# A change to a kernel

A Trainium2 kernel in Tile for eight cores. Each change is traced through the code before it is run; then its result is given, and at the end why.

## The inputs

From the reference program:

~~~python
kernel_name = 'mk_conv_seq_d2_conv_nchw128_r2_251faa'
~~~

The reference program's inputs, by name, type and shape, before any split over the cores:

~~~text
x: bfloat16 [8, 64, 64, 64]
L0_conv_k_td: bfloat16 [9, 64, 64]
L0_conv_k_dt: bfloat16 [9, 64, 64]
L0_conv_k_lr: bfloat16 [9, 64, 64]
L0_conv_k_rl: bfloat16 [9, 64, 64]
L1_conv_w_fc1: bfloat16 [16, 64]
L1_conv_ln1_w: bfloat16 [16]
L1_conv_ln1_b: bfloat16 [16]
L1_conv_w_fc2: bfloat16 [1600, 16]
L1_conv_ln2_w: bfloat16 [64]
L1_conv_ln2_b: bfloat16 [64]
L1_conv_w_expand: bfloat16 [256, 64]
L1_conv_w_shrink: bfloat16 [64, 256]
L1_conv_grn_gamma: bfloat16 [256]
L1_conv_grn_beta: bfloat16 [256]
~~~

## The kernel

This version passes the check below.

~~~python
import contextlib
from concourse import bass, mybir
from concourse.libnrt import PhysicalAddress, get_dma_mask_from_physical, logical_to_physical_core_id
from concourse.masks import make_identity
F32 = mybir.dt.float32
BF = mybir.dt.bfloat16
ALU = mybir.AluOpType
ACT = mybir.ActivationFunctionType
AX = mybir.AxisListType
CHUNKS = [(256 * j, 256) for j in range(8)]
ORDER = """
A.0.0.0 A.0.0.1 A.0.0.2 A.0.1.0 A.0.1.1 A.0.1.2 Bz.0 A.1.0.0 A.1.0.1 A.1.0.2 A.1.1.0 A.1.1.1 A.1.1.2 Bs.0 Cz.0 Cs.0 u2.0
ve.0 A.2.0.0 Bz.1 A.2.0.1 mx.0 A.2.0.2 pw.0 A.2.1.0 Bs.1 Cz.1 A.2.1.1 Cs.1 A.2.1.2 D.0 u2.1 A.3.0.0 Bz.2 ve.1 A.3.0.1
zn.0 mx.1 A.3.0.2 pw.1 A.3.1.0 A.3.1.1 Cz.2 A.3.1.2 Bz.3 Bs.2 Cs.2 u2.2 ve.2 E.0.0 E.0.1 D.1 GE.0.0 mx.2 GE.0.1 A.4.0.0
A.4.0.1 Cz.3 A.4.0.2 Bs.3 zn.1 Cs.3 A.4.1.0 Sd.0.0.2 A.4.1.1 u2.3 pw.2 Sp.0.1.3 A.4.1.2 E.1.0 ve.3 Sa.0.0.2 Sd.0.1.3
Bz.4 Bs.4 D.2 E.1.1 Cz.4 Cs.4 H.2 GE.1.0 zn.2 mx.3 Sr.0.1.3 u2.4 pw.3 E.2.0 ve.4 GE.1.1 D.3 mx.4 Sd.1.0.0 zn.3 pw.4
E.2.1 GE.2.0 Sp.2.0.5 D.4 E.3.0 H.2 GE.2.1 E.3.1 GE.3.0 GE.3.1 Sd.1.1.0 zn.4 E.4.0 GE.4.0 Sd.2.1.0 E.4.1 Sp.3.1.5 GE.4.1
Sr.2.0.5 Sd.4.0.0 Sd.3.0.2 Sr.3.1.5 Sa.3.0.2 Sa.4.1.1
"""
def input_shard_spec():
    return {"x": (("core_a", "core_b", "hbm"), None, None, None)}
def route(src_rank, arm):
    base = arm.logical - arm.logical % 8
    s = logical_to_physical_core_id(base + src_rank, arm.node_id_4, trn_type="TRN2")
    d = logical_to_physical_core_id(base, arm.node_id_4, trn_type="TRN2")
    return get_dma_mask_from_physical(s, d), PhysicalAddress.from_phys(d, node_id=arm.node_id_4)
def kernel(tc, ins, outs):
    nc = tc.nc
    ins = {k: v[tuple(slice(None) for _ in v.shape)] for k, v in ins.items()}
    out = outs[0][tuple(slice(None) for _ in range(4))]
    x = ins["x"]
    xf = x.rearrange("b c h w -> (b c) (h w)")
    with tc.sbuf_pool(name="main", bufs=1) as P, contextlib.ExitStack() as scope:
        O = P.tile([128, 2048], BF, name="O")
        every = P.tile([128, 7 * 2048], BF, name="every")
        raw = P.tile([128, 4096], BF, name="raw")
        Y = P.tile([128, 64, 36], BF, name="Y")
        Z = P.tile([128, 68, 36], BF, name="Z")
        R = P.tile([128, 32, 64], BF, name="R")
        Q = P.tile([128, 2, 34, 36], BF, name="Q")
        W = {}
        kn = ["L0_conv_k_td", "L0_conv_k_dt", "L0_conv_k_lr", "L0_conv_k_rl"]
        for n in kn:
            W[n] = P.tile([128, 5, 128], BF, name="W" + n)
        def load_w(n, e0, e1):
            k = ins[n].rearrange("t i o -> i t o")
            w = W[n][:].rearrange("p d (e o) -> p (d e) o", e=2)
            e0.dma_start(out=w[0:64, 0:9, :], in_=k)
            e1.dma_start(out=w[64:128, 1:10, :], in_=k)
        def load_x(h0, h1, e0, e1):
            e0.dma_start(out=raw[64:128, h0 * 64:h1 * 64], in_=xf[:, h0 * 64:h1 * 64])
            e1.dma_start(out=raw[0:64, h0 * 64:h1 * 64 - 1], in_=xf[:, h0 * 64 + 1:h1 * 64])
        load_w(kn[0], nc.sync, nc.gpsimd)
        load_x(0, 8, nc.scalar, nc.sync)
        for n in kn:
            nc.vector.memset(W[n][0:64, 4, 64:128], 0.0)
            nc.vector.memset(W[n][64:128, 0, 0:64], 0.0)
        nc.vector.memset(Y[:, :, 0:2], 0.0)
        nc.vector.memset(Y[:, :, 34:36], 0.0)
        load_x(8, 64, nc.sync, nc.scalar)
        nc.gpsimd.memset(Z[:, 2:66, 0:2], 0.0)
        nc.gpsimd.memset(Z[:, 2:66, 34:36], 0.0)
        nc.gpsimd.memset(Z[:, 0:2, :], 0.0)
        nc.gpsimd.memset(Z[:, 66:68, :], 0.0)
        nc.gpsimd.memset(Q[:, :, 0, :], 0.0)
        nc.gpsimd.memset(Q[:, :, 33, :], 0.0)
        fc1 = P.tile([16, 128], BF, name="fc1")
        fst = P.tile([125, 13, 16], BF, name="fst")
        ln1 = P.tile([16, 2], BF, name="ln1")
        ln2 = P.tile([64, 2], BF, name="ln2")
        wex = P.tile([128, 2, 64], BF, name="wex")
        wsh = P.tile([64, 256], BF, name="wsh")
        grn = P.tile([128, 2, 2], BF, name="grn")
        load_w(kn[1], nc.sync, nc.sync)
        f2 = ins["L1_conv_w_fc2"]
        nc.sync.dma_start(out=fst[:, 0:12, :], in_=f2[0:1500].rearrange("(i p) r -> p i r", p=125))
        nc.sync.dma_start(out=fst[0:100, 12, :], in_=f2[1500:1600])
        nc.sync.dma_start(out=wex[:], in_=ins["L1_conv_w_expand"].rearrange("(g p) c -> p g c", p=128))
        nc.sync.dma_start(out=wsh[:], in_=ins["L1_conv_w_shrink"])
        for p in range(2):
            nc.sync.dma_start(out=fc1[:, 64 * p:64 * p + 64], in_=ins["L1_conv_w_fc1"])
        for i, n in enumerate(["L1_conv_ln1_w", "L1_conv_ln1_b"]):
            nc.sync.dma_start(out=ln1[:, i:i + 1], in_=ins[n].rearrange("(c a) -> c a", a=1))
        for i, n in enumerate(["L1_conv_ln2_w", "L1_conv_ln2_b"]):
            nc.sync.dma_start(out=ln2[:, i:i + 1], in_=ins[n].rearrange("(c a) -> c a", a=1))
        for i, n in enumerate(["L1_conv_grn_gamma", "L1_conv_grn_beta"]):
            nc.sync.dma_start(out=grn[:, i, :], in_=ins[n].rearrange("(g c) -> c g", g=2))
        for n in kn[2:]:
            load_w(n, nc.sync, nc.sync)
        ident = P.tile([128, 128], BF, name="ident")
        m32 = P.tile([128, 32], BF, name="m32")
        c16 = P.tile([16, 16], BF, name="c16")
        rep = P.tile([16, 128], BF, name="rep")
        selq = P.tile([128, 4], BF, name="selq")
        bmask = P.tile([128, 128], BF, name="bmask")
        b0m = P.tile([128, 128], BF, name="b0m")
        b1m = P.tile([128, 128], BF, name="b1m")
        ones = P.tile([128, 128], F32, name="ones")
        mhalf = P.tile([128, 8], F32, name="mhalf")
        phalf = P.tile([128, 2], F32, name="phalf")
        f1c = P.tile([128, 128], F32, name="f1c")
        lnr = P.tile([128, 2], F32, name="lnr")
        fcr = P.tile([125, 13, 128], BF, name="fcr")
        Tp = P.tile([128, 64, 7, 7], BF, name="Tp")
        F = P.tile([128, 2, 3, 3, 128], BF, name="F")
        ln2f = P.tile([64, 1], F32, name="ln2f")
        mh = P.tile([64, 2, 128], BF, name="mh")
        weS = P.tile([64, 256], BF, name="weS")
        weT = P.tile([64, 256], BF, name="weT")
        weZ = P.tile([128, 2, 2, 256], BF, name="weZ")
        wsT = P.tile([128, 2, 128], BF, name="wsT")
        be = P.tile([128, 2], F32, name="be")
        bs = P.tile([128, 1], F32, name="bs")
        gam = P.tile([128, 2], F32, name="gam")
        wsg = P.tile([128, 2, 64], BF, name="wsg")
        mean4 = P.tile([128, 128], BF, name="mean4")
        onesb = P.tile([128, 128], BF, name="onesb")
        half = P.tile([128, 1], F32, name="half")
        warm = P.tile([128, 1], BF, name="warm")
        eps = P.tile([128, 1], F32, name="eps")
        nc.gpsimd.memset(eps[:], 1e-6)
        colsum = P.tile([128, 64], F32, name="colsum")
        psum01 = P.tile([128, 1], F32, name="psum01")
        make_identity(nc, ident[:])
        nc.gpsimd.tensor_add(m32[:], ident[:, 0:32], ident[:, 32:64])
        nc.gpsimd.tensor_add(m32[:], m32[:], ident[:, 64:96])
        nc.gpsimd.tensor_add(m32[:], m32[:], ident[:, 96:128])
        nc.gpsimd.tensor_scalar(c16[:], ident[0:16, 0:16], -1.0 / 16, 1.0 / 4096, ALU.add, ALU.mult)
        for t, v in ((selq, 0.0), (bmask, 0.0), (rep, 0.0), (ones, 1.0 / 64), (mean4, 1.0 / 256), (onesb, 1.0 / 64), (half, 0.5e-6), (mhalf, -0.5), (phalf, 0.5), (f1c, 0.0), (fcr, 0.0), (Tp, 0.0), (F, 0.0), (weZ, 0.0)):
            nc.gpsimd.memset(t[:], v)
        for k in range(4):
            s = slice(32 * k, 32 * k + 32)
            nc.gpsimd.memset(selq[s, k:k + 1], 1.0 / 64)
            nc.gpsimd.memset(bmask[s, s], 1.0)
            nc.gpsimd.tensor_copy(rep[:, 32 * k:32 * k + 16], ident[0:16, 0:16])
        for h in range(2):
            nc.gpsimd.tensor_scalar(
                mh[:, h, :].rearrange("p (k c) -> p k c", c=32),
                ident[0:64, 32 * h:32 * h + 32].rearrange("p (k c) -> p k c", k=1).to_broadcast([64, 4, 32]), -1.0 / 64, None, ALU.add)
        def prep(PP):
            for k in range(4):
                nc.gpsimd.tensor_copy(fcr[:, 0:12, 32 * k:32 * k + 16], fst[:, 0:12, :])
                nc.gpsimd.tensor_copy(fcr[0:100, 12, 32 * k:32 * k + 16], fst[0:100, 12, :])
                yield
            t1 = PP.tile([128, 512], F32, name="t1", tag="t")
            nc.tensor.matmul(t1[:, 0:16], fc1[:], c16[:], start=True, stop=True)
            for k in range(4):
                nc.scalar.copy(f1c[:, 32 * k:32 * k + 16], t1[:, 0:16])
            yield
            t1b = PP.tile([128, 512], F32, name="t1b", tag="t")
            nc.tensor.matmul(t1b[:, 0:2], rep[:], ln1[:], start=True, stop=True)
            nc.scalar.copy(lnr[:], t1b[:, 0:2])
            yield
            nc.gpsimd.tensor_scalar(b0m[:], bmask[:], lnr[:, 0:1], None, ALU.mult)
            nc.gpsimd.tensor_scalar(b1m[:], bmask[:], lnr[:, 1:2], None, ALU.mult)
            yield
            for k in range(4):
                tt = PP.tile([128, 512], F32, name="tt", tag="t")
                blocks = range(4 * k, min(4 * k + 4, 13))
                for j in blocks:
                    rows = 125 if j < 12 else 100
                    nc.tensor.matmul(tt[:, 125 * (j - 4 * k):125 * (j - 4 * k) + rows], fcr[0:rows, j, :], ident[0:rows, 0:rows], start=True, stop=True)
                    yield
                nch = 20 if k < 3 else 4
                nc.scalar.copy(Tp[:, 20 * k:20 * k + nch, 1:6, 1:6], tt[:, 0:25 * nch].rearrange("p (c a b) -> p c a b", a=5, b=5))
                yield
            for g in range(2):
                t2 = PP.tile([128, 512], F32, name="t2", tag="t")
                nc.tensor.matmul(t2[0:64, 0:128], wex[:, g, :], ident[:], start=True, stop=True)
                nc.scalar.copy(weT[:, 128 * g:128 * g + 128], t2[0:64, 0:128])
                yield
                t3 = PP.tile([128, 512], F32, name="t3", tag="t")
                nc.tensor.matmul(t3[:, 0:64], wsh[:, 128 * g:128 * g + 128], ident[0:64, 0:64], start=True, stop=True)
                nc.scalar.copy(wsT[:, g, 0:64], t3[:, 0:64])
                nc.scalar.copy(wsT[:, g, 64:128], t3[:, 0:64])
                yield
            nc.scalar.copy(ln2f[:], ln2[:, 0:1])
            nc.scalar.mul(weS[:], weT[:], ln2f[:])
            t4 = PP.tile([128, 512], F32, name="t4", tag="t")
            for g in range(2):
                nc.tensor.matmul(t4[:, g:g + 1], weT[:, 128 * g:128 * g + 128], ln2[:, 1:2], start=True, stop=True)
            nc.scalar.copy(be[:], t4[:, 0:2])
            nc.gpsimd.tensor_copy(gam[:], grn[:, 0, :])
            for g in range(2):
                nc.scalar.mul(wsg[:, g, :], wsT[:, g, 0:64], gam[:, g:g + 1])
            yield
            t5 = PP.tile([128, 512], F32, name="t5", tag="t")
            for g in range(2):
                nc.tensor.matmul(t5[:, 0:1], wsT[:, g, :], grn[:, 1, g:g + 1], start=(g == 0), stop=(g == 1))
            nc.scalar.copy(bs[:], t5[:, 0:1])
            yield
            for h in range(2):
                t6 = PP.tile([128, 512], F32, name="t6", tag="t")
                nc.tensor.matmul(t6[:, 0:256], mh[:, h, :], weS[:], start=True, stop=True)
                for k in range(4):
                    s = slice(32 * k, 32 * k + 32)
                    nc.scalar.copy(weZ[s, k & 1, h, :], t6[s, 0:256])
                    yield
            for k in range(4):
                ph, pw = k >> 1, k & 1
                s = slice(32 * k, 32 * k + 32)
                for dw in range(3):
                    for ow in range(2):
                        b = 2 * (dw - 1) + pw - ow + 2
                        if not 0 <= b <= 4:
                            continue
                        for h in range(2):
                            eng = nc.gpsimd.tensor_copy if h else nc.scalar.copy
                            for oh in range(2):
                                a = 2 * (0 - 1) + ph - oh + 2
                                eng(F[s, h, dw, :, 64 * oh + 32 * ow:64 * oh + 32 * ow + 32],
                                    Tp[s, 32 * h:32 * h + 32, a + 1:a + 6:2, b + 1].rearrange("p c d -> p d c"))
                        yield
            nc.scalar.activation(warm[:], ones[:, 0:1], ACT.Sqrt)
            yield
        hsq = P.tile([128, 1], BF, name="hsq")
        hv = P.tile([128, 1], F32, name="hv")
        L0 = P.tile([128, 128], BF, name="L0")
        L1 = P.tile([128, 128], BF, name="L1")
        epv = P.tile([128, 1], F32, name="epv")
        wc = P.tile([128, 2, 3, 3, 128], BF, name="wc")
        G = P.tile([128, 2, 64, 64], BF, name="G")
        ss = P.tile([128, 2, 10], F32, name="ss")
        nc.gpsimd.memset(ss[:], 0.0)
        with tc.psum_pool(name="pv", bufs=1) as PV:
            hp = PV.tile([128, 16], F32, name="hp", tag="v")
            wps = PV.tile([128, 512], F32, name="wps", tag="rp")
            def junk():
                nc.tensor.matmul(wps[:], W[kn[3]][:, 2, :], Z[:, 2:18, 2:34], start=True, stop=True)
            with tc.psum_pool(name="pscan", bufs=4) as PS, tc.psum_pool(name="pprep", bufs=2) as PP, tc.sbuf_pool(name="kscan", bufs=2) as KS:
                def keep(n, prev, reps=12):
                    nc.tensor.matmul(wps[:, 0:32 * reps], W[n][:, 2, :], prev[:, 2:34].rearrange("p (a m) -> p a m", a=1).to_broadcast([128, reps, 32]), start=True, stop=True)
                def step(n, prev, new, cur, rev, acc=None):
                    ps = PS.tile([128, 32], F32, name="ps")
                    order = list(range(5))
                    if rev:
                        order = order[::-1]
                    for i, d in enumerate(order):
                        nc.tensor.matmul(ps[:], W[n][:, d, :], prev[:, d:d + 32], start=(i == 0), stop=(i == 4))
                    keep(n, prev)
                    kw = {} if acc is None else {"accum_out": acc}
                    nc.vector.scalar_tensor_tensor(out=new, in0=ps[:], scalar=0.0, in1=cur, op0=ALU.max, op1=ALU.add, **kw)
                def rawrow(h):
                    return raw[:, h * 64:h * 64 + 64:2]
                todo = prep(PP)
                nc.vector.tensor_copy(Y[:, 0, 2:34], rawrow(0))
                k = 0
                for h in range(1, 64):
                    step(kn[0], Y[:, h - 1, :], Y[:, h, 2:34], rawrow(h), k & 1)
                    k += 1
                    if h >= 36:
                        next(todo, None)
                def rephase(h):
                    q, m = h & 1, h >> 1
                    for pw in range(2):
                        dst = Z[64 * (1 - q):64 * (1 - q) + 64, 2 + pw:66:2, 2 + m]
                        src = Y[64 * (1 - pw):64 * (1 - pw) + 64, h, 2:34]
                        if pw == q:
                            nc.scalar.copy(dst, src)
                        else:
                            nc.gpsimd.tensor_copy(dst, src)
                rephase(63)
                for h in range(62, -1, -1):
                    step(kn[1], Y[:, h + 1, :], Y[:, h, 2:34], Y[:, h, 2:34], k & 1)
                    k += 1
                    rephase(h)
                cc = scope.enter_context(tc.collective(replica_groups=[list(range(8))], shared_outs=[every[:]], sems=len(CHUNKS)))
                for w in range(1, 64):
                    step(kn[2], Z[:, 1 + w, :], Z[:, 2 + w, 2:34], Z[:, 2 + w, 2:34], k & 1)
                    k += 1
                    next(todo, None)
                for _ in todo:
                    pass
                Rv = R[:].rearrange("p (m e) w -> p e m w", e=2)
                def column(w):
                    if w >= 2:
                        j = KS.tile([128, 32], BF, name="j")
                        nc.scalar.activation(j[:], Z[:, 2 + w, 2:34], ACT.Copy, accum_out=colsum[:, w:w + 1])
                    for b in range(2):
                        for q in range(2):
                            hf = 1 - q
                            dst = Rv[64 * b:64 * b + 64, q, :, w]
                            src = Z[64 * hf:64 * hf + 64, 2 + w, 2 + 16 * b:18 + 16 * b]
                            if b == hf:
                                nc.scalar.copy(dst, src)
                            else:
                                nc.gpsimd.tensor_copy(dst, src)
                column(63)
                for w in range(62, -1, -1):
                    step(kn[3], Z[:, 3 + w, :], Z[:, 2 + w, 2:34], Z[:, 2 + w, 2:34], k & 1, colsum[:, w:w + 1] if w < 2 else None)
                    k += 1
                    if w == 1:
                        nc.vector.tensor_reduce(out=psum01[:], in_=colsum[:, 1:64], axis=AX.X, op=ALU.add)
                    if w >= 1:
                        column(w)
                    if w % 16 == 0:
                        for kb in range(4):
                            ph, pw = kb >> 1, kb & 1
                            for h in range(2):
                                s0 = 64 * (1 - ph) + 32 * h
                                nc.sync.dma_start(out=Q[32 * kb:32 * kb + 32, h, 1 + w // 2:9 + w // 2, :], in_=Z[s0:s0 + 32, 2 + w + pw:18 + w:2, :])
            ms = scope.enter_context(contextlib.ExitStack())
            ms.enter_context(tc.manual_schedule(engines={mybir.EngineType.PE, mybir.EngineType.Activation, mybir.EngineType.DVE, mybir.EngineType.Pool}))
            for i, c in enumerate((psum01[:], colsum[:, 0:1])):
                nc.tensor.matmul(hp[:, 0:1], f1c[:], c, start=(i == 0), stop=(i == 1))
            with tc.psum_pool(name="pz", bufs=2) as PZ, tc.psum_pool(name="pe", bufs=2) as PE_, tc.sbuf_pool(name="wk", bufs=4) as K:
                vp = PZ.tile([128, 2, 256], F32, name="z")
                junk()
                nc.scalar.activation(hsq[:], hp[:, 0:1], ACT.Square)
                nc.vector.tensor_scalar(L0[:], b0m[:], hp[:, 0:1], None, ALU.mult)
                nc.tensor.matmul(vp[:, 0, 0:1], onesb[:], hsq[:], start=True, stop=True)
                junk()
                nc.scalar.activation(hv[:], vp[:, 0, 0:1], ACT.Sqrt, bias=eps[:])
                nc.scalar.activation(warm[:], be[:, 0:1], ACT.Gelu)
                nc.vector.tensor_scalar(L1[:], b1m[:], hv[:], None, ALU.mult)
                parts = [(24, 8), (16, 8), (8, 8), (4, 4), (0, 4)]
                T = [{} for _ in parts]
                def A(k, h, dw):
                    q, nw = parts[k]
                    n = 32 * nw
                    t = T[k]
                    if (h, dw) == (0, 0):
                        t["z"] = PZ.tile([128, 2, 256], F32, name="z")
                    for dh in range(3):
                        nc.tensor.matmul(t["z"][:, h, 0:n].rearrange("p (w m) -> p w m", m=32), wc[:, h, dw, dh, :],
                                         Q[:, h, q + dw:q + dw + nw, 1 + dh:33 + dh], start=(dw == 0 and dh == 0), stop=(dw == 2 and dh == 2))
                def Bz(k):
                    n = 32 * parts[k][1]
                    t = T[k]
                    t["zc"] = K.tile([128, 2, 256], BF, name="zc")
                    nc.scalar.copy(t["zc"][:, :, 0:n], t["z"][:, :, 0:n])
                def Bs(k):
                    n = 32 * parts[k][1]
                    t = T[k]
                    t["sq"] = K.tile([128, 2, 256], BF, name="sq")
                    zc = t["zc"][:, :, 0:n]
                    nc.vector.tensor_mul(t["sq"][:, :, 0:n], zc, zc)
                def stat(k, i, d):
                    v = T[k]["v"]
                    for b in range(parts[k][1] // 4):
                        for h in range(2):
                            nc.tensor.matmul(v[:, i, 4 * b:4 * b + 4], d[:, h, 128 * b:128 * b + 128], selq[:], start=(h == 0), stop=(h == 1))
                def Cz(k):
                    T[k]["v"] = PV.tile([128, 2, 8], F32, name="v", tag="v")
                    stat(k, 1, T[k]["zc"])
                def Cs(k):
                    stat(k, 0, T[k]["sq"])
                def u2(k):
                    t = T[k]
                    t["u2"] = K.tile([128, 8], F32, name="u2")
                    m = parts[k][1]
                    nc.scalar.activation(t["u2"][:, 0:m], t["v"][:, 1, 0:m], ACT.Square)
                def ve(k):
                    t = T[k]
                    t["ve"] = K.tile([128, 8], F32, name="ve")
                    m = parts[k][1]
                    nc.vector.scalar_tensor_tensor(out=t["ve"][:, 0:m], in0=t["v"][:, 0, 0:m], scalar=1.0, in1=t["u2"][:, 0:m], op0=ALU.mult, op1=ALU.subtract)
                def mx(k):
                    t = T[k]
                    m = parts[k][1]
                    nc.gpsimd.tensor_scalar(t["ve"][:, 0:m], t["ve"][:, 0:m], 0.0, epv[:], ALU.max, ALU.add)
                def pw(k):
                    t = T[k]
                    m = parts[k][1]
                    t["rs"] = K.tile([128, 8], BF, name="rs")
                    nc.gpsimd.tensor_tensor(t["rs"][:, 0:m], t["ve"][:, 0:m], mhalf[:, 0:m], ALU.pow)
                def D(k):
                    t = T[k]
                    n = 32 * parts[k][1]
                    rs = t["rs"]
                    rp = PV.tile([128, 256], F32, name="rp", tag="rp")
                    for b in range(n // 128):
                        for j in range(4):
                            nc.tensor.matmul(rp[32 * j:32 * j + 32, 128 * b:128 * b + 128], rs[:, 4 * b + j:4 * b + j + 1].to_broadcast([128, 32]), ident[:], start=True, stop=True)
                    t["rp"] = rp
                def zn(k):
                    t = T[k]
                    n = 32 * parts[k][1]
                    rp = t["rp"]
                    t["zn"] = K.tile([128, 2, 256], BF, name="zn")
                    nc.vector.tensor_mul(t["zn"][:, :, 0:n], rp[:, 0:n].rearrange("p (h f) -> p h f", h=1).to_broadcast([128, 2, n]), t["zc"][:, :, 0:n])
                def E(k, g):
                    t = T[k]
                    nw = parts[k][1]
                    n = 32 * nw
                    t[g] = PE_.tile([128, 2, 512], F32, name="e", tag="e")
                    ev = t[g][:, :, 0:2 * n].rearrange("p h (m w e) -> p h e w m", e=2, w=nw)
                    for pw in range(2):
                        for h in range(2):
                            for ph in range(2):
                                s = slice(64 * ph, 64 * ph + 64)
                                nc.tensor.matmul(ev[:, ph, pw], weZ[s, pw, h, 128 * g:128 * g + 128], t["zn"][s, h, 0:n], start=(h == 0), stop=(h == 1))
                def ws(k):
                    q, nw = parts[k]
                    return slice(2 * q, 2 * q + 2 * nw)
                def GE(k, g):
                    nw = parts[k][1]
                    gv = G[:, g, :, ws(k)].rearrange("p (m e) w -> p e m w", e=2)
                    nc.scalar.activation(gv, T[k][g][:, :, 0:64 * nw].rearrange("p e (m w) -> p e m w", w=2 * nw), ACT.Gelu, bias=be[:, g:g + 1])
                def sums(k, g, m):
                    n = 2 * parts[k][1]
                    first = {0: "d", 1: "a", 2: "d", 3: "d", 4: "a", 5: "p"}[m]
                    if m in (0, 1, 5):
                        todo = [(first, slice(0, 64), k)]
                    else:
                        todo = [(first, slice(0, 32), k), ({2: "a", 3: "p", 4: "p"}[m], slice(32, 64), 5 + k)]
                    return n, {e: (hs, ss[:, g, j:j + 1]) for e, hs, j in todo}
                def Sd(k, g, m):
                    n, w = sums(k, g, m)
                    hs, acc = w["d"]
                    gw = G[:, g, hs, ws(k)]
                    jk = K.tile([128, 64, 16], BF, name="jkd")
                    nc.vector.tensor_tensor_reduce(out=jk[:, hs, 0:n], in0=gw, in1=gw, scale=1.0, scalar=0.0, op0=ALU.mult, op1=ALU.add, accum_out=acc)
                def Sa(k, g, m):
                    n, w = sums(k, g, m)
                    hs, acc = w["a"]
                    jk = K.tile([128, 64, 16], BF, name="jka")
                    nc.scalar.activation(jk[:, hs, 0:n], G[:, g, hs, ws(k)], ACT.Square, accum_out=acc)
                def Sp(k, g, m):
                    n, w = sums(k, g, m)
                    hs, acc = w["p"]
                    c = hs.stop - hs.start
                    T[k]["p", g] = K.tile([128, 1024], BF, name="jkp")
                    gw = G[:, g, hs, ws(k)]
                    nc.gpsimd.tensor_mul(T[k]["p", g][:, 0:c * n].rearrange("p (h w) -> p h w", w=n), gw, gw)
                def Sr(k, g, m):
                    n, w = sums(k, g, m)
                    hs, acc = w["p"]
                    c = (hs.stop - hs.start) * n
                    jk = K.tile([128, 1024], BF, name="jkr")
                    nc.vector.tensor_scalar(jk[:, 0:c], T[k]["p", g][:, 0:c], 1.0, None, ALU.mult, ALU.add, accum_out=acc)
                def H(k):
                    if "h" not in T[0]:
                        T[0]["h"] = PZ.tile([128, 2, 256], F32, name="z")
                    for i in range(k):
                        nc.tensor.matmul(T[0]["h"][:, 0, :], W[kn[3]][:, 2, :], Z[:, 2:10, 2:34], start=True, stop=True)
                kc = K.tile([128, 6, 384], BF, name="kc")
                kps = [None] * 6
                def kp(i, l):
                    if l == 0:
                        if i == 0:
                            e = PE_.tile([128, 2, 512], F32, name="kp", tag="e")
                            kps[0], kps[1] = e[:, 0, 0:384], e[:, 1, 0:384]
                        elif i == 2:
                            kps[i] = PZ.tile([128, 2, 256], F32, name="z")[:].rearrange("p a b -> p (a b)")[:, 0:384]
                        elif i == 3:
                            kps[i] = PE_.tile([128, 2, 512], F32, name="kp", tag="e")[:, 0, 0:384]
                        elif i > 3:
                            kps[i] = PV.tile([128, 512], F32, name="kps", tag=("rp", "v")[i - 4])[:, 0:384]
                    nc.tensor.matmul(kps[i], (L0, L1)[l][:], F[:, i // 3, i % 3].rearrange("p a b -> p (a b)"), start=(l == 0), stop=(l == 1))
                def mask(i, eng, src):
                    eng.tensor_mul(wc[:, i // 3, i % 3].rearrange("p a (k c) -> p (a k) c", c=32),
                                   src.rearrange("p (k c) -> p k c", c=32),
                                   m32[:].rearrange("p (k c) -> p k c", k=1).to_broadcast([128, 12, 32]))
                def direct(i):
                    mask(i, nc.vector, kps[i])
                def staged(i, eng):
                    nc.scalar.copy(kc[:, i, :], kps[i])
                    mask(i, eng, kc[:, i, :])
                for i, l in ((0, 0), (1, 0), (4, 0), (0, 1), (1, 1), (4, 1), (2, 0), (2, 1), (5, 0), (5, 1), (3, 0), (3, 1)):
                    kp(i, l)
                nc.vector.tensor_scalar(epv[:], hv[:], hv[:], 1e-6, ALU.mult, ALU.mult)
                direct(0)
                direct(1)
                staged(4, nc.gpsimd)
                staged(2, nc.vector)
                direct(3)
                staged(5, nc.vector)
                column(0)
                run = {f.__name__: f for f in (A, Bz, Bs, Cz, Cs, u2, ve, mx, pw, D, zn, E, GE, Sd, Sa, Sp, Sr, H)}
                for step_ in ORDER.split():
                    f, *args = step_.split(".")
                    run[f](*map(int, args))
                s2 = P.tile([128, 2], F32, name="s2")
                gx = P.tile([128, 2], BF, name="gx")
                rn = P.tile([128, 1], F32, name="rn")
                wg = P.tile([128, 2, 64], F32, name="wg")
                wf = P.tile([128, 2, 64], BF, name="wf")
                mp = PV.tile([128, 1], F32, name="mp", tag="v")
                nc.tensor.matmul(mp[:], ones[:], half[:], start=True, stop=False)
                H(20)
                nc.vector.tensor_reduce(out=s2[:], in_=ss[:], axis=AX.X, op=ALU.add)
                nc.gpsimd.tensor_tensor(gx[:], s2[:], phalf[:, 0:2], ALU.pow)
                for g in range(2):
                    nc.tensor.matmul(mp[:], mean4[:], gx[:, g:g + 1], start=False, stop=(g == 1))
                nc.vector.tensor_mul(wg[:], wsg[:], gx[:].rearrange("p (g a) -> p g a", a=1).to_broadcast([128, 2, 64]))
                nc.vector.reciprocal(rn[:], mp[:])
                nc.vector.scalar_tensor_tensor(out=wf[:], in0=wg[:], scalar=rn[:], in1=wsT[:, :, 0:64], op0=ALU.mult, op1=ALU.add)
        Gf = G[:].rearrange("p g h w -> p g (h w)")
        Rf = R[:].rearrange("p h w -> p (h w)")
        with tc.psum_pool(name="po", bufs=4) as PO:
            for j, (s0, n) in enumerate(CHUNKS):
                o = PO.tile([128, 512], F32, name="o")
                for b in range(2):
                    for g in range(2):
                        f0 = 2048 * b + s0
                        nc.tensor.matmul(o[64 * b:64 * b + 64, 0:n], wf[:, g, :], Gf[:, g, f0:f0 + n], start=(g == 0), stop=(g == 1))
                nc.vector.scalar_tensor_tensor(out=O[:, s0:s0 + n], in0=o[:, 0:n], scalar=bs[:], in1=Rf[:, s0:s0 + n], op0=ALU.add, op1=ALU.add)
        ms.close()
        ms.enter_context(tc.manual_schedule(engines={mybir.EngineType.SP, mybir.EngineType.Activation, mybir.EngineType.Pool}))
        of = out.rearrange("r c h w -> r c (h w)")
        for arm in tc.SwitchCoreId([mybir.EngineType.Pool, mybir.EngineType.SP, mybir.EngineType.Activation]):
            rank = arm.logical % 8
            if rank:
                mask, pa = route(rank, arm)
                for j, (s0, n) in enumerate(CHUNKS):
                    e0 = 7 * s0 + (rank - 1) * n
                    cc.remote_dma(every[:, e0:e0 + n], O[:, s0:s0 + n], remote_sem=cc.sems[j], pid=pa.pnc, routing_id=pa.rid, dma_engine_mask=mask)
            else:
                cc.wait_entry_barrier(synchronizes=[])
                inc = sum(bin(route(r, arm)[0]).count("1") for r in range(1, 8))
                for j, (s0, n) in enumerate(CHUNKS):
                    cc.wait_inc(cc.sems[j], inc, acquire=[every[:, 7 * s0:7 * (s0 + n)]])
                ob = of.rearrange("r c (b f) -> r b c f", b=2)
                def own(f0, f1, eng):
                    eng.dma_start(out=ob[0, :, :, f0:f1], in_=O[:, f0:f1])
                def others(j):
                    s0, n = CHUNKS[j]
                    for b in range(2):
                        nc.sync.dma_start(
                            out=ob[1:8, b, :, s0:s0 + n].rearrange("r c f -> c r f"),
                            in_=every[64 * b:64 * b + 64, 7 * s0:7 * (s0 + n)].rearrange("p (r f) -> p r f", r=7))
                own(0, 512, nc.scalar)
                own(512, 1280, nc.scalar)
                others(0)
                own(1280, 2048, nc.sync)
                for j in range(1, 8):
                    others(j)
~~~

## The check

Each version is built for the chip and then run in the instruction-level simulator with its race detector on. The run must end, and the outputs must be finite and agree with the reference within bounds. A version can fail by a data race, a semaphore race, a deadlock, NaN or inf, wrong values, a read of memory that it has not written, or a refusal by the build. The simulator fills memory that was never written with NaN and refuses most reads of bytes that still belong to an earlier tile. Tile gives a tile its slot at its first write; tiles of one tag take their slots in the order in which the code first writes them, while other ready work may be reordered; a deadlock over slots is found when the kernel is built.

## Change 1, to the kernel above

~~~diff
--- before.py
+++ after.py
@@ -50,8 +50,8 @@
         def load_x(h0, h1, e0, e1):
             e0.dma_start(out=raw[64:128, h0 * 64:h1 * 64], in_=xf[:, h0 * 64:h1 * 64])
             e1.dma_start(out=raw[0:64, h0 * 64:h1 * 64 - 1], in_=xf[:, h0 * 64 + 1:h1 * 64])
-        load_w(kn[0], nc.sync, nc.gpsimd)
-        load_x(0, 8, nc.scalar, nc.sync)
+        load_w(kn[0], nc.sync, nc.sync)
+        load_x(0, 8, nc.scalar, nc.scalar)
         for n in kn:
             nc.vector.memset(W[n][0:64, 4, 64:128], 0.0)
             nc.vector.memset(W[n][64:128, 0, 0:64], 0.0)
@@ -230,7 +230,7 @@
             with tc.psum_pool(name="pscan", bufs=4) as PS, tc.psum_pool(name="pprep", bufs=2) as PP, tc.sbuf_pool(name="kscan", bufs=2) as KS:
                 def keep(n, prev, reps=12):
                     nc.tensor.matmul(wps[:, 0:32 * reps], W[n][:, 2, :], prev[:, 2:34].rearrange("p (a m) -> p a m", a=1).to_broadcast([128, reps, 32]), start=True, stop=True)
-                def step(n, prev, new, cur, rev, acc=None):
+                def step(n, prev, new, cur, rev, acc=None, split=None):
                     ps = PS.tile([128, 32], F32, name="ps")
                     order = list(range(5))
                     if rev:
@@ -238,12 +238,18 @@
                     for i, d in enumerate(order):
                         nc.tensor.matmul(ps[:], W[n][:, d, :], prev[:, d:d + 32], start=(i == 0), stop=(i == 4))
                     keep(n, prev)
+                    if split is not None:
+                        for pw in range(2):
+                            s = slice(64 * (1 - pw), 64 * (1 - pw) + 64)
+                            nc.vector.scalar_tensor_tensor(out=split[pw], in0=ps[s, :], scalar=0.0, in1=cur[s, :], op0=ALU.max, op1=ALU.add)
+                        return
                     kw = {} if acc is None else {"accum_out": acc}
                     nc.vector.scalar_tensor_tensor(out=new, in0=ps[:], scalar=0.0, in1=cur, op0=ALU.max, op1=ALU.add, **kw)
                 def rawrow(h):
                     return raw[:, h * 64:h * 64 + 64:2]
                 todo = prep(PP)
-                nc.vector.tensor_copy(Y[:, 0, 2:34], rawrow(0))
+                for pw in range(2):
+                    nc.vector.tensor_copy(Y[64 * (1 - pw):64 * (1 - pw) + 64, 0, 2:34], raw[64:128, pw:64:2])
                 k = 0
                 for h in range(1, 64):
                     step(kn[0], Y[:, h - 1, :], Y[:, h, 2:34], rawrow(h), k & 1)
@@ -261,9 +267,11 @@
                             nc.gpsimd.tensor_copy(dst, src)
                 rephase(63)
                 for h in range(62, -1, -1):
-                    step(kn[1], Y[:, h + 1, :], Y[:, h, 2:34], Y[:, h, 2:34], k & 1)
+                    direct_z = [Z[64:128, 2 + pw:66:2, 2] for pw in range(2)] if h == 0 else None
+                    step(kn[1], Y[:, h + 1, :], Y[:, h, 2:34], Y[:, h, 2:34], k & 1, split=direct_z)
                     k += 1
-                    rephase(h)
+                    if h:
+                        rephase(h)
                 cc = scope.enter_context(tc.collective(replica_groups=[list(range(8))], shared_outs=[every[:]], sems=len(CHUNKS)))
                 for w in range(1, 64):
                     step(kn[2], Z[:, 1 + w, :], Z[:, 2 + w, 2:34], Z[:, 2 + w, 2:34], k & 1)
@@ -481,25 +489,39 @@
                 H(20)
                 nc.vector.tensor_reduce(out=s2[:], in_=ss[:], axis=AX.X, op=ALU.add)
                 nc.gpsimd.tensor_tensor(gx[:], s2[:], phalf[:, 0:2], ALU.pow)
-                for g in range(2):
-                    nc.tensor.matmul(mp[:], mean4[:], gx[:, g:g + 1], start=False, stop=(g == 1))
-                nc.vector.tensor_mul(wg[:], wsg[:], gx[:].rearrange("p (g a) -> p g a", a=1).to_broadcast([128, 2, 64]))
-                nc.vector.reciprocal(rn[:], mp[:])
-                nc.vector.scalar_tensor_tensor(out=wf[:], in0=wg[:], scalar=rn[:], in1=wsT[:, :, 0:64], op0=ALU.mult, op1=ALU.add)
+                def grn_tail():
+                    for g in range(2):
+                        nc.tensor.matmul(mp[:], mean4[:], gx[:, g:g + 1], start=False, stop=(g == 1))
+                    nc.vector.tensor_mul(wg[:], wsg[:], gx[:].rearrange("p (g a) -> p g a", a=1).to_broadcast([128, 2, 64]))
+                    nc.vector.reciprocal(rn[:], mp[:])
+                    nc.vector.scalar_tensor_tensor(out=wf[:], in0=wg[:], scalar=rn[:], in1=wsT[:, :, 0:64], op0=ALU.mult, op1=ALU.add)
         Gf = G[:].rearrange("p g h w -> p g (h w)")
         Rf = R[:].rearrange("p h w -> p (h w)")
-        with tc.psum_pool(name="po", bufs=4) as PO:
-            for j, (s0, n) in enumerate(CHUNKS):
-                o = PO.tile([128, 512], F32, name="o")
-                for b in range(2):
-                    for g in range(2):
+        subs = [(0, 128), (128, 128)] + [(256 * j, 256) for j in range(1, 8)]
+        with tc.psum_pool(name="po", bufs=6) as PO:
+            o = {}
+            def resid(i):
+                s0, n = subs[i]
+                o[i] = PO.tile([128, 512], F32, name="o")
+                nc.tensor.matmul(o[i][:, 0:n], ident[:], Rf[:, s0:s0 + n], start=True, stop=False)
+            grn_tail()
+            for i in range(6):
+                resid(i)
+            for i, (s0, n) in enumerate(subs):
+                if i >= 6:
+                    resid(i)
+                for g in range(2):
+                    for b in range(2):
                         f0 = 2048 * b + s0
-                        nc.tensor.matmul(o[64 * b:64 * b + 64, 0:n], wf[:, g, :], Gf[:, g, f0:f0 + n], start=(g == 0), stop=(g == 1))
-                nc.vector.scalar_tensor_tensor(out=O[:, s0:s0 + n], in0=o[:, 0:n], scalar=bs[:], in1=Rf[:, s0:s0 + n], op0=ALU.add, op1=ALU.add)
+                        nc.tensor.matmul(o[i][64 * b:64 * b + 64, 0:n], wf[:, g, :], Gf[:, g, f0:f0 + n], start=False, stop=(g == 1))
+                if i % 2:
+                    nc.scalar.activation(O[:, s0:s0 + n], o[i][:, 0:n], ACT.Identity, bias=bs[:])
+                else:
+                    nc.vector.tensor_scalar(O[:, s0:s0 + n], o[i][:, 0:n], bs[:], None, ALU.add)
         ms.close()
         ms.enter_context(tc.manual_schedule(engines={mybir.EngineType.SP, mybir.EngineType.Activation, mybir.EngineType.Pool}))
         of = out.rearrange("r c h w -> r c (h w)")
-        for arm in tc.SwitchCoreId([mybir.EngineType.Pool, mybir.EngineType.SP, mybir.EngineType.Activation]):
+        for arm in tc.SwitchCoreId([mybir.EngineType.Pool, mybir.EngineType.SP]):
             rank = arm.logical % 8
             if rank:
                 mask, pa = route(rank, arm)
@@ -512,17 +534,13 @@
                 for j, (s0, n) in enumerate(CHUNKS):
                     cc.wait_inc(cc.sems[j], inc, acquire=[every[:, 7 * s0:7 * (s0 + n)]])
                 ob = of.rearrange("r c (b f) -> r b c f", b=2)
-                def own(f0, f1, eng):
-                    eng.dma_start(out=ob[0, :, :, f0:f1], in_=O[:, f0:f1])
                 def others(j):
                     s0, n = CHUNKS[j]
                     for b in range(2):
                         nc.sync.dma_start(
                             out=ob[1:8, b, :, s0:s0 + n].rearrange("r c f -> c r f"),
                             in_=every[64 * b:64 * b + 64, 7 * s0:7 * (s0 + n)].rearrange("p (r f) -> p r f", r=7))
-                own(0, 512, nc.scalar)
-                own(512, 1280, nc.scalar)
-                others(0)
-                own(1280, 2048, nc.sync)
-                for j in range(1, 8):
+                for f0, f1 in ((0, 512), (512, 1280), (1280, 2048)):
+                    nc.sync.dma_start(out=ob[0, :, :, f0:f1], in_=O[:, f0:f1])
+                for j in range(8):
                     others(j)
~~~

### Trace

**Step 1. The hunks in order.**
- `load_w(kn[0], nc.sync, nc.sync)` and `load_x(0, 8, nc.scalar, nc.scalar)` alter only the issuing queues for W0 and raw.
- `step` gains `split`: two DVE instructions on 64-partition halves of `ps` and `cur`.
- Y row 0 is filled by two copies from `raw[64:128]`.
- At h = 0 the second scan writes `Z[64:128, 2+pw:66:2, 2]` directly and skips `rephase(0)`.
- The GRN tail becomes `grn_tail()`, called after pools PV, PZ and PE_ have closed. It touches `mp`, `gx`, `wg`, `rn`, `wf`.
- The output loop has 9 pieces and 6 PSUM slots. The residual enters by an identity matmul, and evacuation alternates DVE and ACT.
- The switch drops Activation, and rank 0 stores its own data from SP.

**Step 2. Loads.** Could the two halves, now on one queue, rely on order? `w[0:64, 0:9, :]` and `w[64:128, 1:10, :]` are disjoint. The memsets fill block 9 on 0:64 and block 0 on 64:128. The raw halves are disjoint too. Each reader depends on the completion of its own loads, so nothing needs queue order.

**Step 3. Row 0.** `raw[64:128, i]` holds x[i] and `raw[0:64, i]` holds x[i+1]. The old copy gave the low half x[1], x[3], …, x[63]. The new copy with pw = 1 takes `raw[64:128, 1:64:2]`, columns 1, 3, …, 63, into Y[0:64]: the same 32 values. With pw = 0 it takes columns 0…62 into Y[64:128]. `load_x(0, 8, ...)` writes all 512 columns on 64:128, so column 63 is written. Column 511 of the low half stays unwritten, but `rawrow(7)` ends at 448+62 = 510. There is one SBUF input per instruction.

**Step 4. The split at h = 0.** `rephase(0)` would have had q = 0, m = 0: destination `Z[64:128, 2+pw:66:2, 2]`, source Y half `64*(1-pw)`. The new code has pw = 0: s = 64:128; pw = 1: s = 0:64; both write Z[64:128], at rows 2, 4, …, 64 and 3, 5, …, 65. That is the same placement. Shapes are [64, 32] throughout. Rounding to bf16 happened once before the copy and happens once now.

Are the operands legal? `ps[s, :]` is the only PSUM tensor and `cur[s, :]` the only SBUF one, both starting in the same quadrant. The Trainium skill's page on VectorE ties the hang to two SBUF inputs in different quadrants, which this is not.

Does anyone still need Y row 0 updated? Its only later reader was `rephase(0)`. Step w = 1 of the third scan reads Z[:, 2, :], whose column 2 on the high half now comes from DVE through Z, a tracked tile. Column 2 on the low half comes from `rephase(1)`: q = 1, destination half 0, m = 0. Every column is covered.

**Step 5. Residual arithmetic.** `nc.tensor.matmul(o[i][:, 0:n], ident[:], Rf[...], start=True, stop=False)` yields R in 128 partitions × n columns. It clears the bank's bits and sets those columns. Then come four matmuls: g = 0, b = 0, 1 and g = 1, b = 0, 1, all `start=False`. Does any second start wipe a partial sum? Each o is [128, 512] F32, exactly one bank, and only `resid` starts there. The page on PSUM says a matmul without the first flag adds where the bit is set, and it is set on all four quadrants. The sum is R + wf·G, and `bs` is added on evacuation. This matches the old expression.

R's writers include `column(0)`, traced earlier; PE reads R as an ordinary tracked access. The contraction is 128 with bf16 on both sides.

**Step 6. Piece indices.** subs is (0,128), (128,128), (256,256), …, (1792,256). This covers 2048 without gaps. For the last piece with b = 1, f0 = 2048+1792 and ends at 4096, the size of a G plane. CHUNK 0 is written by i = 0 (DVE) and i = 1 (ACT); its senders read O[:, 0:256] and so depend on both.

Evacuation: `nc.scalar.activation(..., ACT.Identity, bias=bs[:])` reads PSUM with a [128,1] F32 bias. The skill's ScalarE page lists cheap functions such as identity as filler in every table set. The DVE form is `tensor_scalar` with a [128,1] scalar, of the form already used.

**Step 7. Slots in PO.** Six residuals fill slots 0 to 5. At i = 6, `resid(6)` needs the slot of o[0], whose last reader is the DVE evacuation at i = 0, already traced before it. i = 7 needs o[1], read by ACT; i = 8 needs o[2]. No PE instruction stands in front of the evacuation it waits for, so in-order issue under `manual_schedule` has no cycle. Six banks fit in eight once the earlier pools are closed.

**Step 8. `mp` after its pool.** `mp` is PV's tag "v" tile, and PV's `with` ends before `Gf = ...`. `grn_tail()` then adds two matmuls into `mp` and reads it by `nc.vector.reciprocal(rn[:], mp[:])`. Can PO take that bank first? The old banks were PV 2, PZ 2, PE_ 4, so all 8 were used and PO very likely overlaps `mp`.

The code calls `grn_tail()` before `resid(0)`, and slots are given at first write. If the release of `mp` depends on all its accessors, `resid(0)` waits for the reciprocal, which depends only on earlier instructions: gx, and two PE matmuls ahead of `resid`. There is no cycle. Were `resid` first, PE would wait on a release that needs later PE work; the printed order avoids that. Releases are generated per tile over all accessors, after the whole trace. Whether the builder refuses a tile whose pool has closed is not shown by the printed lines. Other tail tiles (`wg`, `wf`, `rn`, `gx`) belong to P, still open.

**Step 9. `mp` contents.** The start matmul with `ones` and `half` runs before H(20); H(20) writes a PZ bank. Both accumulations then find their bits set. The last has `stop=(g == 1)`. The values are as before.

**Step 10. The arms.** Does anything in the arms still use Activation? `own` on `nc.scalar` is gone; all printed stores are `nc.sync`, and SP stays in the list. The issuing engine of `cc.remote_dma` and the waits is not printed. Semaphore counts are unchanged: eight sems, seven senders each. Rank 0's own stores cover 0:512, 512:1280, 1280:2048, read O after all evacuations, and wait on no other core.

**Step 11. Weighing.** Data placement, accumulation bits and slot cycles close. The riskiest new access is the late use of `mp` beyond its pool; it closes with `grn_tail()` standing before the first `resid(i)`, given releases that follow all accessors. Should that not hold, a refusal or a read of another tile's bytes would come first. The forecast is a pass, with that doubt kept.

Verdict before the run: it passes the check (chance of passing: 69 in 100).

### Result

The version passed the check.

## Why change 1 passed

A near version deadlocked:

~~~text
concourse.bass_interp.DeadlockException: Deadlock detected!
Core 0, ins I-3425, BassTilePoolBoundary (release boundary of pool pv) from kernel.py::225 deadlocked waiting for instruction I-3441, InstMatmult from kernel.py::494 to complete in instruction I-3425
Core 0, ins I-3425, BassTilePoolBoundary (release boundary of pool pv) from kernel.py::225 deadlocked waiting for instruction I-3442, InstMatmult from kernel.py::494 to complete in instruction I-3425
Core 0, ins I-3425, BassTilePoolBoundary (release boundary of pool pv) from kernel.py::225 deadlocked waiting for instruction I-3444, InstReciprocal from kernel.py::496 to complete in instruction I-3425
[cut]
~~~

From that version to this one:

~~~diff
--- before.py
+++ after.py
@@ -505,7 +505,7 @@
                 o[i] = PO.tile([128, 512], F32, name="o")
                 nc.tensor.matmul(o[i][:, 0:n], ident[:], Rf[:, s0:s0 + n], start=True, stop=False)
+            grn_tail()
             for i in range(6):
                 resid(i)
-            grn_tail()
             for i, (s0, n) in enumerate(subs):
                 if i >= 6:
~~~

The easiest place to break is `mp`, a tile of pool `pv` that `grn_tail()` still writes and reads after that pool's `with` has ended. The preceding pools hold 2 + 2 + 4 = 8 PSUM banks and `po` asks for 6, so all six of its banks come from closed pools, though `pz` and `pe` alone held six; that bank-sharing with `pv` is involved is likely, since the message names `pv`'s boundary.

The call `grn_tail()` before `for i in range(6): resid(i)` keeps it right. The near version has the same lines with the call after the six residuals. Its message says that the release boundary of pool pv waits for I-3441 and I-3442, InstMatmult, and I-3444, InstReciprocal: the two `mp` matmuls and `nc.vector.reciprocal(rn[:], mp[:])`.

The other half of the cycle, cut from the message, is likely this: the residual matmuls need banks behind that boundary, and PE, listed in `tc.manual_schedule`, keeps the written order, so the `mp` matmuls stand behind them. The message shows the release of `pv` waiting for these late accesses to its tile. With the tail first, those accesses need only earlier work. The near version's deadlock was found with no program shown to have reached a chip.

The trace in hindsight. The forecast was right. Step 8 decided it: it named `mp`, counted the banks as 2 + 2 + 4, and foretold the cycle that would arise "Were `resid` first", which is the near version's failure.

Step 10 is false in "read O after all evacuations": the printed `own` store of `O[:, 0:512]` overlaps only pieces 0, 1 and 2 (0:128, 128:256, 256:512), and nothing printed makes it wait for the other six.

Step 8 left open whether the builder refuses a tile used after its pool closed, and spoke only of per-tile releases; the pass settles that there is no refusal, and the message shows a boundary for the whole pool. Step 10 rested on the unprinted issuing engine of `cc.remote_dma`.

To carry over. When a change uses a PSUM tile after its pool has closed, check that every remaining access stands, on an engine kept in written order, before the first instruction that needs a bank from the next pool.
